# A change to a kernel

A Trainium2 kernel in raw Bass. Each change is traced through the code before it is run; then its result is given, and at the end why.

## The inputs

From the reference program:

~~~python
kernel_name = 'mk_decoder_preln_d2_seqx_r8_9af73f'
~~~

The reference program's inputs, by name, type and shape:

~~~text
x: float32 [64, 64, 128]
ctx_768: float32 [64, 64, 96]
L0_attn_W_in: float32 [512, 128]
L0_attn_conv_w: float32 [256, 1, 4]
L0_attn_conv_b: float32 [256]
L0_attn_W_x: float32 [40, 256]
L0_attn_W_dt: float32 [256, 8]
L0_attn_b_dt: float32 [256]
L0_attn_A_log: float32 [256, 16]
L0_attn_D: float32 [256]
L0_attn_W_out: float32 [128, 256]
L0_xattn_Wq: float32 [128, 128]
L0_xattn_bq: float32 [128]
L0_xattn_Wk: float32 [96, 128]
L0_xattn_bk: float32 [128]
L0_xattn_Wv: float32 [96, 128]
L0_xattn_bv: float32 [128]
L0_xattn_Wo: float32 [128, 128]
L0_xattn_bo: float32 [128]
L0_ffn_Wg: float32 [128, 8]
L0_ffn_W1: float32 [8, 128, 512]
L0_ffn_b1: float32 [8, 512]
L0_ffn_W2: float32 [8, 512, 128]
L0_ffn_b2: float32 [8, 128]
L1_attn_in_proj_weight: float32 [384, 128]
L1_attn_in_proj_bias: float32 [384]
L1_attn_out_proj_weight: float32 [128, 128]
L1_attn_out_proj_bias: float32 [128]
L1_xattn_Wq: float32 [128, 128]
L1_xattn_bq: float32 [128]
L1_xattn_Wk: float32 [96, 128]
L1_xattn_bk: float32 [128]
L1_xattn_Wv: float32 [96, 128]
L1_xattn_bv: float32 [128]
L1_xattn_Wo: float32 [128, 128]
L1_xattn_bo: float32 [128]
L1_ffn_router_w: float32 [8, 128]
L1_ffn_gate_w: float32 [8, 128, 256]
L1_ffn_gate_b: float32 [8, 256]
L1_ffn_up_w: float32 [8, 128, 256]
L1_ffn_up_b: float32 [8, 256]
L1_ffn_down_w: float32 [8, 256, 128]
L1_ffn_down_b: float32 [8, 128]
~~~

## The kernel

This version passes the check below. Parts that the changes do not touch are left out, as marked.

~~~python
import numpy as np
from contextlib import ExitStack
import concourse.bass as bass
from concourse import mybir
BATCH, SEQ, D, DC = 64, 64, 128, 96
TOKENS = BATCH * SEQ
P = 128
GROUP = 512
TILES = GROUP // P
GROUPS = TOKENS // GROUP
EXPERTS = 8
HEADS, HD = 16, 8
# ... lines 13 to 34 left out
def bc(ap, axis, n):
    ap = ap.unsqueeze(axis)
    shape = list(ap.shape)
    shape[axis] = n
    return ap.broadcast_to(shape)
# ... lines 40 to 72 left out
def layer_norm_moments(v, link, ln):
    v.tensor_tensor(ln.sum[:, :], ln.stats[:, :, 1], ln.stats[:, :, 4], ALU.add)
    v.tensor_tensor(ln.diff[:, :], ln.stats[:, :, 1], ln.stats[:, :, 4], ALU.subtract)
# ... lines 76 to 79 left out
def layer_norm_apply(v, x, ln, xn):
    for t in range(TILES):
        ins = v.tensor_scalar(xn[:, t, :], x[:, t, :], ln.mean[:, t:t + 1], ln.rstd[:, t:t + 1],
                              ALU.subtract, ALU.mult)
# ... lines 84 to 91 left out
def mamba_phase(nc, pre, w, src, x):
    N = 16
# ... lines 94 to 100 left out
    CHUNKS = 4
    PER = N // CHUNKS
    DECAYS, DBXS, STATES, SCALED = 3, 4, 3, 3
    HALF = GROUP // 2
    with ExitStack() as ctx:
# ... lines 106 to 121 left out
        xs = m.sb("xs", [P, 3, 2, GROUP])
# ... lines 123 to 125 left out
        e1 = m.sb("e1", [P, 2, GROUP])
        e1p = m.sb("e1p", [P, 2, GROUP])
        lnv = m.sb("lnv", [P, 2, GROUP])
# ... lines 129 to 131 left out
        b_sb = m.sb("b_sb", [P, N, GROUP])
        dbx = m.sb("dbx", [P, DBXS, 2, GROUP])
# ... lines 134 to 148 left out
        xs_psum, zg_ready, xs_ready = m.sem("xs_psum"), m.sem("zg_ready"), m.sem("xs_ready")
        xd_psum, low_ready, c_psum, c_ready = m.sem("xd_psum"), m.sem("low_ready"), m.sem("c_psum"), m.sem("c_ready")
        bc_ready, bc_out = m.sem("bc_ready"), m.sem("bc_out")
        b_in = [m.sem(f"b_in{i}") for i in range(CHUNKS)]
        dt_psum, abs_ready, relu_ready = m.sem("dt_psum"), m.sem("abs_ready"), m.sem("relu_ready")
        soft_link, ln_ready = m.sem("soft_link"), m.sem("ln_ready")
        err_ready, fix_ready, dt_ready, u_ready = m.sem("err_ready"), m.sem("fix_ready"), m.sem("dt_ready"), m.sem("u_ready")
        da_ready, dbx_ready, scan_done = m.sem("da_ready"), m.sem("dbx_ready"), m.sem("scan_done")
# ... lines 157 to 160 left out
        NW = 10
        def xg(g):
            return x[:, g * TILES:(g + 1) * TILES, :]
        def bank(name, g):
            first = {"xT": pM[:, 0, :], "x0": pM[:, 1, :], "x1": pT[:, 0, :, :].rearrange("p a b -> p (a b)"),
                     "xd": pT[:, 1, :, :].rearrange("p a b -> p (a b)"), "dt0": pM[:, 0, :], "dt1": pM[:, 1, :],
                     "c": pY[:, :, :].rearrange("p a b -> p (a b)"),
                     "z0": pT[:, 0, :, :].rearrange("p a b -> p (a b)"),
                     "z1": pT[:, 1, :, :].rearrange("p a b -> p (a b)")}
            side = {"xd": 0, "yB": 1, "dt0": 0, "dt1": 1, "c": 0, "z0": 1, "z1": 0, "xT": 1, "out": 0, "x0": 1, "x1": 0}
            if g == 0 and name in first:
                return first[name]
            if g == 1 and name == "xT":
                return pM[:, 0, :]
            return pM[:, side[name], :]
        @block.sync
        def _(sp):
            def load(g, n, sem):
                sp.dma_start(x[:, g * TILES:(g + n) * TILES, :],
                             src.rearrange("(n p) d -> p n d", p=P)[:, g * TILES:(g + n) * TILES, :]
                             ).then_inc(sem, 16)
            load(0, 1, x_first)
            for buf, name in ((ident, "ident"), (w_in_t, "w_in_t"), (conv_b, "conv_b"), (w_x, "w_x"),
                              (w_dt, "w_dt"), (b_dt, "b_dt"), (a_neg, "a_log"), (d_skip, "d_skip"),
                              (w_out_t, "w_out_t")):
                sp.dma_start(everything(buf), w[name if name == "ident" else f"{pre}_{name}"]).then_inc(w_in, 16)
            sp.dma_start(conv_w, w[pre + "_conv_w"].rearrange("a b c -> (a b c)").partition_broadcast(P)
                         ).then_inc(w_in, 16)
            load(1, GROUPS - 1, x_rest)
            def send_rows(g):
                sp.wait_ge(bc_ready, g + 1)
                sp.dma_start(rows_bc[g % 2], bc_sb[:, :]).then_inc(bc_out, 16)
                sp.wait_ge(bc_out, 16 * (g + 1))
            def load_b(g, i):
                reach(sp, dbx_ready, (g - 1) * N + (i + 1) * PER)
                sp.dma_start(b_sb[:, i * PER:(i + 1) * PER, :],
                             rows_bc[g % 2, i * PER:(i + 1) * PER, :].partition_broadcast(P)).then_inc(b_in[i], 16)
            sp.wait_ge(x_first, 16)
            sp.wait_ge(x_rest, 16)
            for g in range(GROUPS):
                send_rows(g)
                for i in range(CHUNKS):
                    load_b(g, i)
        @block.gpsimd
        def _(pool):
            pool.memset(ln.minus_half[:, :], -0.5).then_inc(consts, 1)
            pool.memset(xnT[:, :, 0:PAD], 0.0).then_inc(consts, 1)
            pool.memset(zeros[:, :], 0.0).then_inc(consts, 1)
            pool.wait_ge(consts, 3)
            def rstd(g):
                pool.wait_ge(var_ready, g + 1)
                pool.tensor_tensor(ln.rstd[:, :], ln.var_eps[:, :], ln.minus_half[:, :],
                                   ALU.pow).then_inc(rstd_ready, 1)
            def normalised(g):
                pool.wait_ge(rstd_ready, g + 1)
                pool.wait_ge(xT_psum, g)
                for t in range(TILES):
                    ins = pool.tensor_scalar(xn[:, t, :], xg(g)[:, t, :], ln.mean[:, t:t + 1], ln.rstd[:, t:t + 1],
                                             ALU.subtract, ALU.mult)
                ins.then_inc(xn_ready, 1)
            def soft_fix(g):
                pool.wait_ge(ln_ready, g + 1)
                pool.wait_ge(err_ready, g + 1)
                pool.tensor_tensor(lnv[:, :, :], lnv[:, :, :], e1[:, :, :], ALU.subtract).then_inc(fix_ready, 1)
            def make_u(g):
                pool.wait_ge(dt_ready, g + 1)
                pool.wait_ge(xs_ready, g + 1)
                pool.tensor_tensor(u[:, g % 2, :, :], dt[:, g % 2, :, :], xs[:, g % 3, :, :],
                                   ALU.mult).then_inc(u_ready, 1)
                pool.wait_ge(u_ready, g + 1)
            def gate(g):
                pool.wait_ge(y_used, g + 1)
                pool.wait_ge(zg_ready, g + 1)
                pool.tensor_tensor(y_sum[:, :, :], y_sum[:, :, :], z[:, g % 2, :, :], ALU.mult).then_inc(y_ready, 1)
            def times_b(k):
                g, n = k // N, k % N
                if n % PER == 0:
                    pool.wait_ge(b_in[n // PER], 16 * (g + 1))
                reach(pool, scan_done, 2 * (k - DBXS + 1))
                pool.tensor_tensor(dbx[:, k % DBXS, :, :], u[:, g % 2, :, :], bc(b_sb[:, n, :], 1, 2),
# ... lines 241 to 251 stand in the diff
                if n == 8 and c >= 1:
                    gate(c - 1)
                if n == 13 and c + 1 < GROUPS:
                    soft_fix(c + 1)
                if n == 15 and c + 1 < GROUPS:
                    make_u(c + 1)
            gate(GROUPS - 1)
        @block.vector
        def _(v):
            v.memset(pA[:, :, :, 0:1], 0.0).then_inc(a_clear, 1)
            v.wait_ge(consts, 3)
            v.wait_ge(x_first, 16)
            link = linker(v, Count(chain, 0))
            def layer_norm(g):
                if g == 1:
                    v.wait_ge(x_rest, 16)
# ... lines 268 to 273 stand in the diff
                layer_norm_apply(v, xg(g), ln, xn).then_inc(xn_ready, 1)
                v.wait_ge(xn_ready, g + 1)
            def rounding_of_1p(g):
                v.wait_ge(soft_link, 2 * g + 2)
                v.scalar_tensor_tensor(e1[:, :, :], e1p[:, :, :], -1.0, e1[:, :, :], ALU.add,
                                       ALU.subtract).then_inc(err_ready, 1)
            def make_dt(g):
                reach(v, da_ready, 2 * (g - 1) * N)
                reach(v, u_ready, g - 1)
                v.wait_ge(fix_ready, g + 1)
                v.wait_ge(relu_ready, 2 * g + 2)
                v.tensor_tensor(dt[:, g % 2, :, :], lnv[:, :, :], relu[:, :, :], ALU.add).then_inc(dt_ready, 1)
            def scan(k, half):
                v.wait_ge(da_ready, 2 * k + half + 1)
                if half == 0:
                    v.wait_ge(dbx_ready, k + 1)
                    reach(v, ta_psum, k - STATES + 1)
                    reach(v, tb_psum, k - STATES + 1)
                v.tensor_tensor_scan(h[:, k % STATES, half, :],
                                     pA[:, (2 * k + half) % DECAYS, :, :].rearrange("p b t -> p (b t)"),
                                     dbx[:, k % DBXS, half, :], 0.0, ALU.mult, ALU.add).then_inc(scan_done, 1)
            def times_c(k):
                g, n = k // N, k % N
                v.wait_ge(tb_psum, k + 1)
                v.wait_ge(c_ready, g + 1)
                reach(v, tb_used, k)
                if n == 0:
                    reach(v, yb_psum, g - 1)
                for t in range(2):
                    c_col = cT[:, g % 2, 2 + t, n:n + 1]
                    if n == 0:
                        ins = v.tensor_scalar(acc[:, g % 2, t, :], pT[:, 1, t, :], c_col, None, ALU.mult)
                    else:
                        ins = v.scalar_tensor_tensor(acc[:, g % 2, t, :], pT[:, 1, t, :], c_col, acc[:, g % 2, t, :],
                                                     ALU.mult, ALU.add)
                ins.then_inc(tb_used, 1)
            def skip_first(g):
                v.wait_ge(y_psum, (g + 1) * N)
                reach(v, o_psum, g)
                for half in range(2):
                    ins = v.scalar_tensor_tensor(y_sum[:, half, 0:HALF], xs[:, g % 3, half, 0:HALF],
                                                 d_skip[:, half:half + 1], pY[:, half, :], ALU.mult, ALU.add)
                ins.then_inc(ya_used, 1)
            def skip_last(g):
                v.wait_ge(yb_psum, g + 1)
                for half in range(2):
                    ins = v.scalar_tensor_tensor(y_sum[:, half, HALF:GROUP], xs[:, g % 3, half, HALF:GROUP],
                                                 d_skip[:, half:half + 1],
                                                 bank("yB", g)[:, half * HALF:(half + 1) * HALF], ALU.mult, ALU.add)
                ins.then_inc(y_used, 1)
            def residual(g):
                v.wait_ge(o_psum, g + 1)
                v.tensor_tensor(xg(g), bank("out", g).rearrange("p (t d) -> p t d", d=D), xg(g),
                                ALU.add).then_inc(o_done, 1)
            layer_norm(0)
            normalised(0)
            v.wait_ge(w_in, 16 * NW)
            v.tensor_tensor(w_taps[:, :, :, :], conv_w.rearrange("p (a b c) -> p a b c", a=TAPS, b=2),
                            bc(w_in_t[:, 0:2, :], 1, TAPS), ALU.mult)
            v.wait_ge(a_exp, 1)
            v.tensor_scalar(a_neg[:, :, :], a_neg[:, :, :], -1.0, None, ALU.mult).then_inc(setup, 1)
            layer_norm(1)
            normalised(1)
            rounding_of_1p(0)
            v.wait_ge(xT_psum, 2)
# ... lines 339 to 345 stand in the diff
                    skip_first(c - 1)
                if k < K:
                    scan(k, 0)
                    scan(k, 1)
                if k >= 1:
                    times_c(k - 1)
                if n == 4 and c >= 1:
                    skip_last(c - 1)
                if n == 12 and c >= 1:
                    residual(c - 1)
                if n == 1 and c + 2 < GROUPS and k < K:
                    layer_norm(c + 2)
                if c + 1 < GROUPS:
                    if n == 8:
                        rounding_of_1p(c + 1)
                    if n == 12:
                        make_dt(c + 1)
            skip_first(GROUPS - 1)
            skip_last(GROUPS - 1)
            residual(GROUPS - 1)
        @block.scalar
        def _(act):
            act.preload_act_table_set(EXP_AND_LN)
            act.wait_ge(w_in, 16 * NW)
            act.activation(a_neg[:, :, :], a_neg[:, :, :], ACT.Exp).then_inc(a_exp, 1)
            act.wait_ge(setup, 1)
            act.wait_ge(consts, 3)
            act.wait_ge(a_clear, 1)
            def copy_xT(g):
                reach(act, z_psum, 2 * g)
                reach(act, xs_psum, 2 * g)
                act.wait_ge(xT_psum, g + 1)
                act.activation(xnT[:, :, PAD:PAD + SEQ], bank("xT", g).rearrange("p (b t) -> p b t", t=SEQ),
                               ACT.Identity).then_inc(xnT_ready, 1)
            def copy_z(g, half):
                reach(act, y_ready, g - 1)
                act.wait_ge(z_psum, 2 * g + half + 1)
                act.activation(z[:, g % 2, half, :], bank(f"z{half}", g), ACT.Identity).then_inc(z_ready, 1)
            def silu_z(g):
                act.wait_ge(z_ready, 2 * g + 2)
                act.activation(z[:, g % 2, :, :], z[:, g % 2, :, :], ACT.Silu).then_inc(zg_ready, 1)
            def silu_x(g):
                reach(act, y_used, g - 2)
                reach(act, u_ready, g - 2)
                for half in range(2):
                    act.wait_ge(xs_psum, 2 * g + half + 1)
                    ins = act.activation(xs[:, g % 3, half, :], bank(f"x{half}", g), ACT.Silu,
                                         bias=conv_b[:, half:half + 1])
                ins.then_inc(xs_ready, 1)
            def copy_rows(g):
                act.wait_ge(xd_psum, g + 1)
                reach(act, dt_psum, 2 * g)
                act.activation(dt_low[:, :], bank("xd", g)[32:32 + RANK, :], ACT.Identity).then_inc(low_ready, 1)
                reach(act, bc_out, 16 * g)
                reach(act, c_psum, g)
                act.activation(bc_sb[:, :], bank("xd", g)[0:32, :], ACT.Identity).then_inc(bc_ready, 1)
            def copy_c(g):
                act.wait_ge(c_psum, g + 1)
                reach(act, tb_used, (g - 1) * N)
                act.activation(cT[:, g % 2, :, :].rearrange("p t n -> p (t n)"), bank("c", g)[:, 0:TILES * N],
                               ACT.Identity).then_inc(c_ready, 1)
                act.wait_ge(c_ready, g + 1)
            def soft_half(g, half):
                reach(act, fix_ready, g)
                reach(act, dt_ready, g)
                act.wait_ge(dt_psum, 2 * g + half + 1)
                act.activation(e1[:, half, :], bank(f"dt{half}", g), ACT.Abs, bias=b_dt[:, half:half + 1]
                               ).then_inc(abs_ready, 1)
                act.activation(relu[:, half, :], bank(f"dt{half}", g), ACT.Relu, bias=b_dt[:, half:half + 1]
                               ).then_inc(relu_ready, 1)
            def soft_exp(g):
                act.wait_ge(abs_ready, 2 * g + 2)
                act.activation(e1[:, :, :], e1[:, :, :], ACT.Exp, scale=-1.0).then_inc(soft_link, 1)
                act.wait_ge(soft_link, 2 * g + 1)
                act.activation(e1p[:, :, :], e1[:, :, :], ACT.Identity, bias=1.0).then_inc(soft_link, 1)
            def logarithm(g):
                act.wait_ge(soft_link, 2 * g + 2)
                act.activation(lnv[:, :, :], e1p[:, :, :], ACT.Ln).then_inc(ln_ready, 1)
            def decay(k, half):
                g, n = k // N, k % N
# ... lines 426 to 447 left out
            for k in range(K + 2):
                c, n = k // N, k % N
                if k < K:
                    if n == 0:
                        act.wait_ge(dt_ready, c + 1)
# ... lines 453 to 482 left out
        def _(pe):
# ... lines 484 to 493 left out
            def project_z(g, half):
                if g == 0:
                    pe.wait_ge(xs_ready, 1)
# ... lines 497 to 516 left out
            def project_bcdt(g):
                pe.wait_ge(xs_ready, g + 1)
                for half in range(2):
                    ins = pe.matmul(bank("xd", g)[0:XD, :], w_x[:, half, :], xs[:, g % 3, half, :], start=(half == 0),
# ... lines 521 to 569 left out
            def turn_sum(g):
                pe.wait_ge(tb_used, (g + 1) * N)
                if g + 2 < GROUPS:
                    pe.wait_ge(xs_ready, g + 3)
# ... lines 574 to 657 left out
def sparse_ffn_phase(nc, pre, w, src, dst, gated):
# ... lines 659 to 668 left out
    with ExitStack() as ctx:
# ... lines 670 to 707 left out
        before = m.sb("before", [1, BLOCKS])
# ... lines 709 to 827 left out
        def _(v):
            link = linker(v, Count(chain, 0))
            def layer_norm(lo, hi):
# ... lines 831 to 834 left out
                v.tensor_tensor(diff[:, lo:hi], stats[:, lo:hi, 1], stats[:, lo:hi, 4], ALU.subtract)
# ... lines 836 to 840 left out
            def normal(g):
                v.wait_ge(rstd_ready, 1 if g == 0 else 2)
                for t in range(TILES):
                    n = g * TILES + t
                    ins = v.tensor_scalar(line[:, g, 0, t, 0:D], x[:, n, :], mean[:, n:n + 1], rstd[:, n:n + 1],
                                          ALU.subtract, ALU.mult)
                ins.then_inc(xn_ready, 1)
            def choose(g):
                v.wait_ge(lg_psum, g + 1)
                lg = bank[:, L0 + g % 2, 0:TPG].rearrange("p (t e) -> p t e", e=E)
                revt = bc(rev[:, :], 1, TILES)
                oh1, oh2 = oh[:, 0, :, :], oh[:, 1, :, :]
                link(v.tensor_reduce(max1[:, :], lg, AX.X, ALU.max))
                link(v.tensor_tensor(lgs[:, g, :, :], lg, bc(max1[:, :], 2, E), ALU.subtract))
                link(v.scalar_tensor_tensor(key1[:, :, :], lgs[:, g, :, :], 0.0, revt, ALU.is_ge, ALU.mult))
                link(v.tensor_reduce(kmax1[:, :], key1[:, :, :], AX.X, ALU.max))
                link(v.tensor_tensor(oh1, key1[:, :, :], bc(kmax1[:, :], 2, E), ALU.is_equal))
                link(v.scalar_tensor_tensor(l2[:, :, :], oh1, -3e38, lgs[:, g, :, :], ALU.mult, ALU.add))
                link(v.tensor_reduce(max2[:, g, :], l2[:, :, :], AX.X, ALU.max))
                link(v.tensor_tensor(key2[:, :, :], l2[:, :, :], bc(max2[:, g, :], 2, E), ALU.is_equal))
                link(v.tensor_tensor(key2[:, :, :], key2[:, :, :], revt, ALU.mult))
                link(v.tensor_reduce(kmax2[:, :], key2[:, :, :], AX.X, ALU.max))
                link(v.tensor_tensor(oh2, key2[:, :, :], bc(kmax2[:, :], 2, E), ALU.is_equal))
# ... lines 864 to 871 left out
            def place(g):
                v.wait_ge(rank_psum, g + 1)
                rank = bank[:, R0 + g % 2, 0:TPG].rearrange("p (t e) -> p t e", e=E)
                link(v.tensor_tensor(full[:, :, :], rank, bc(region[:, :], 1, TILES), ALU.add))
                link(v.tensor_tensor(at[:, :, :, :], oh[:, :, :, :], bc(full[:, :, :], 1, 2), ALU.mult))
# ... lines 877 to 897 left out
            link(v.tensor_tensor(over[:, :, :], bc(count[:, :], 2, 16), bc(plan[0:1, 0:16], 1, E), ALU.is_gt))
            link(v.tensor_reduce(nblk[:, :], over[:, :, :], AX.X, ALU.add))
            link(v.tensor_tensor(upto[:, :, :], plan[0:1, 16:16 + E * E].rearrange("p (a b) -> p a b", b=E),
                                 bc(nblk[:, :], 1, E), ALU.mult))
            link(v.tensor_reduce(incl[:, :], upto[:, :, :], AX.X, ALU.add))
            turn = plan[0:1, 16 + E * E:16 + E * E + BLOCKS]
            link(v.tensor_tensor(past[:, :, :], bc(turn, 2, E), bc(incl[:, :], 1, BLOCKS), ALU.is_ge))
            link(v.tensor_reduce(which[:, :], past[:, :, :], AX.X, ALU.add))
            link(v.tensor_tensor(past[:, :, :], past[:, :, :], bc(nblk[:, :], 1, BLOCKS), ALU.mult))
            link(v.tensor_reduce(before[:, :], past[:, :, :], AX.X, ALU.add))
            link(v.tensor_tensor(before[:, :], turn, before[:, :], ALU.subtract))
# ... lines 909 to 932 left out
            def answer(j):
                v.wait_ge(y_psum, j + 1)
                reach(v, y_out[j % XBUFS], 16 * SUBS * (j // XBUFS))
                v.tensor_tensor(yblk[:, j % XBUFS, :, :],
                                bank[:, Y0 + j % 2, 0:BLOCK].rearrange("p (s d) -> p s d", d=D),
                                bc(wbuf[:, j % WBUFS, W1 + W2 + MM:WCAT], 1, SUBS), ALU.add).then_inc(y_done, 1)
# ... lines 939 to 992 left out
        def _(pe):
# ... lines 994 to 1007 left out
            def ranks(g):
# ... lines 1009 to 1012 left out
                pe.matmul(out, ones_bf[:, :], bc(carry_bf[:, g % 2, :], 1, TILES), start=False, stop=False)
                for t in range(TILES - 1):
                    ins = pe.matmul(out[:, t + 1:TILES, :], ones_bf[:, :],
                                    bc(both[:, g % 2, t, :], 1, TILES - 1 - t), start=False, stop=(t == TILES - 2))
# ... lines 1017 to 1082 left out
def attention_stage(nc, m, pre, w, x, bank, ident, ctxT=None, guarded=False):
# ... lines 1084 to 1113 left out
    on = m.sb("on", [P, 2, TILES, D])
# ... lines 1115 to 1208 left out
    def pool_add_bias(pool, g):
# ... lines 1210 to 1215 left out
        pool.tensor_tensor(xg(g), xg(g), bc(bias[:, :], 1, TILES), ALU.add).then_inc(xb_ready, 1)
# ... lines 1217 to 1221 left out
    def less_max(v, n):
# ... lines 1223 to 1225 left out
        if guarded:
            v.wait_ge(lim_done, n + 1)
            v.scalar_tensor_tensor(out, s, -CLAMP, bc(smax[:, n % 4, :], 2, SEQ), ALU.max,
                                   ALU.subtract).then_inc(s_used, 1)
        else:
            v.wait_ge(max_done, n + 1)
            v.tensor_tensor(out, s, bc(smax[:, n % 4, :], 2, SEQ), ALU.subtract).then_inc(s_used, 1)
# ... lines 1233 to 1235 left out
    def normalise(v, q):
# ... lines 1237 to 1242 left out
        v.tensor_tensor(on[:, g % 2, 2 * k:2 * k + 2, :].rearrange("p t (h d) -> p t h d", d=HD),
                        o[:, :, :, 0:HD], bc(rden[:, :, :], 3, HD), ALU.mult).then_inc(o_used, 1)
    def residual(v, g, link=None):
# ... lines 1246 to 1248 left out
        if guarded:
            link(ins)
            v.wait_ge(mask_ready, 1)
            ins = v.copy_predicated(xg(g).rearrange("p t d -> p (t d)"),
                                    bc(nan_mask[:, 0:1].bitcast(I32)[:, 0], 1, GROUP),
# ... lines 1254 to 1260 left out
    def vector_start(v, link, x_wait):
# ... lines 1262 to 1267 left out
        v.tensor_copy(bv_cols[:, :], bc(bv_col[:, 0], 1, P))
# ... lines 1269 to 1276 left out
    def small_constants(v):
        v.wait_ge(w_in, 16 * NW)
        v.tensor_scalar(bq_scaled[:, :], bq[:, :], SCALE, None, ALU.mult)
        v.tensor_copy(bv_cols[:, :], bc(bv_col[:, 0], 1, P))
        v.tensor_scalar(bk_masked[:, :], mask[:, :], bk[:, 0:1], None, ALU.mult).then_inc(setup, 1)
    def vector_start_guarded(v, link):
# ... lines 1283 to 1289 left out
        for g in range(GROUPS):
            reach(v, xT_psum, g - 1)
            for t in range(TILES):
                n = g * TILES + t
                ins = v.tensor_scalar(on[:, g % 2, t, :], x[:, n, :], ln.mean[:, n:n + 1], ln.rstd[:, n:n + 1],
                                      ALU.subtract, ALU.mult)
# ... lines 1296 to 1611 left out
def dispatch_stage(nc, m, pre, w, att, x, bank, ident, gated):
# ... lines 1613 to 1704 left out
    def pool_normal(pool, g):
# ... lines 1706 to 1711 left out
        for t in range(TILES):
            ins = pool.tensor_scalar(line[:, g % RING, 0, t, 0:D], xg(g)[:, t, :], ln.mean[:, t:t + 1],
                                     ln.rstd[:, t:t + 1], ALU.subtract, ALU.mult)
# ... lines 1715 to 1740 left out
    def logits_read(v, link, g):
# ... lines 1742 to 1744 left out
        v.tensor_tensor(lgs[:, g, :, :], lg, bc(max1[:, :], 2, E), ALU.subtract).then_inc(lg_read, 1)
    st.logits_read = logits_read
    def choose(v, link, g):
        revt = bc(rev[:, :], 1, TILES)
# ... lines 1749 to 1752 left out
        link(v.tensor_tensor(oh1, key1[:, :, :], bc(kmax1[:, :], 2, E), ALU.is_equal))
        link(v.scalar_tensor_tensor(l2[:, :, :], oh1, -3e38, lgs[:, g, :, :], ALU.mult, ALU.add))
        link(v.tensor_reduce(max2[:, g, :], l2[:, :, :], AX.X, ALU.max))
        link(v.tensor_tensor(key2[:, :, :], l2[:, :, :], bc(max2[:, g, :], 2, E), ALU.is_equal))
        link(v.tensor_tensor(key2[:, :, :], key2[:, :, :], revt, ALU.mult))
        link(v.tensor_reduce(kmax2[:, :], key2[:, :, :], AX.X, ALU.max))
        link(v.tensor_tensor(oh2, key2[:, :, :], bc(kmax2[:, :], 2, E), ALU.is_equal))
# ... lines 1760 to 1766 left out
    def place(v, link, g):
# ... lines 1768 to 1772 left out
        v.tensor_tensor(full[:, :, :], rank, bc(region[:, :], 1, TILES), ALU.add).then_inc(rank_read, 1)
        v.wait_ge(rank_read, g + 1)
        link(v.tensor_tensor(at[:, :, :, :], oh[:, :, :, :], bc(full[:, :, :], 1, 2), ALU.mult))
# ... lines 1776 to 1778 left out
    def vector_table(v, link):
        v.scalar_tensor_tensor(tail[:, :], region[0:1, :], FAR, count[:, :], ALU.add, ALU.add).then_inc(tail_ready, 1)
        link(v.tensor_tensor(over[:, :, :], bc(count[:, :], 2, 16), bc(plan[0:1, 0:16], 1, E), ALU.is_gt))
        link(v.tensor_reduce(nblk[:, :], over[:, :, :], AX.X, ALU.add))
        link(v.tensor_tensor(upto[:, :, :], plan[0:1, 16:16 + E * E].rearrange("p (a b) -> p a b", b=E),
                             bc(nblk[:, :], 1, E), ALU.mult))
        link(v.tensor_reduce(incl[:, :], upto[:, :, :], AX.X, ALU.add))
        turn = plan[0:1, 16 + E * E:16 + E * E + BLOCKS]
        link(v.tensor_tensor(past[:, :, :], bc(turn, 2, E), bc(incl[:, :], 1, BLOCKS), ALU.is_ge))
        link(v.tensor_reduce(which[:, :], past[:, :, :], AX.X, ALU.add))
        link(v.tensor_tensor(past[:, :, :], past[:, :, :], bc(nblk[:, :], 1, BLOCKS), ALU.mult))
        link(v.tensor_reduce(earlier[:, :], past[:, :, :], AX.X, ALU.add))
        link(v.tensor_tensor(earlier[:, :], turn, earlier[:, :], ALU.subtract))
# ... lines 1792 to 1833 left out
    def ranks(pe, g):
# ... lines 1835 to 1839 left out
        pe.matmul(out, ones_bf[:, :], bc(carry_bf[:, g % 2, :], 1, TILES), start=False, stop=False)
        for t in range(TILES - 1):
            ins = pe.matmul(out[:, t + 1:TILES, :], ones_bf[:, :],
                            bc(both[:, g % 2, t, :], 1, TILES - 1 - t), start=False, stop=(t == TILES - 2))
# ... lines 1844 to 1871 left out
def expert_stage(nc, m, pre, w, d, x, bank, ident, ya, gated, homes=None):
# ... lines 1873 to 1946 left out
    def answer(v, j):
        v.wait_ge(y_psum, j + 1)
        reach(v, y_out[j % XBUFS], 16 * SUBS * (j // XBUFS))
        v.tensor_tensor(yblk[:, j % XBUFS, :, :],
                        bank[:, Y0 + j % 2, 0:BLOCK].rearrange("p (s d) -> p s d", d=D),
                        bc(wbuf[:, j % WBUFS, W1 + W2 + MM:WCAT], 1, SUBS), ALU.add).then_inc(y_done, 1)
# ... lines 1953 to 2310 left out
~~~

## The check

Each version is built for the chip and then run in the instruction-level simulator with its race detector on. The run must end, and the outputs must be finite and agree with the reference within bounds. A version can fail by a data race, a semaphore race, a deadlock, NaN or inf, wrong values, a read of memory that it has not written, or a refusal by the build. The simulator fills memory that was never written with NaN and refuses most reads of bytes that still belong to an earlier tile.

## Change 1, to the kernel above

~~~diff
--- before.py
+++ after.py
@@ -241,11 +241,11 @@
                                    ALU.mult).then_inc(dbx_ready, 1)
             rstd(0)
             rstd(1)
-            soft_fix(0)
-            make_u(0)
+            pool.wait_ge(u_ready, 1)
             for k in range(K):
                 c, n = k // N, k % N
-                times_b(k)
+                if k != 0:
+                    times_b(k)
                 if n == 5 and c + 2 < GROUPS:
                     rstd(c + 2)
                     normalised(c + 2)
@@ -268,6 +268,17 @@
                 reach(v, xn_ready, g)
                 layer_norm_stats(v, link, xg(g), ln)
                 v.tensor_tensor(ln.var_eps[:, :], ln.m2[:, :], ln.dm2[:, :], ALU.add).then_inc(var_ready, 1)
+            def first_products():
+                v.wait_ge(ln_ready, 1)
+                v.wait_ge(err_ready, 1)
+                v.tensor_tensor(lnv[:, :, :], lnv[:, :, :], e1[:, :, :], ALU.subtract).then_inc(fix_ready, 1)
+                make_dt(0)
+                v.wait_ge(dt_ready, 1)
+                v.wait_ge(xs_ready, 1)
+                v.tensor_tensor(u[:, 0, :, :], dt[:, 0, :, :], xs[:, 0, :, :], ALU.mult).then_inc(u_ready, 1)
+                v.wait_ge(u_ready, 1)
+                v.wait_ge(b_in[0], 16)
+                v.tensor_tensor(dbx[:, 0, :, :], u[:, 0, :, :], bc(b_sb[:, 0, :], 1, 2), ALU.mult).then_inc(dbx_ready, 1)
             def normalised(g):
                 reach(v, xT_psum, g)
                 v.wait_ge(rstd_ready, g + 1)
@@ -339,7 +350,7 @@
             v.wait_ge(z_psum, 2)
             v.tensor_copy(xnT[:, :, PAD:PAD + SEQ], bank("xT", 1).rearrange("p (b t) -> p b t", t=SEQ)
                           ).then_inc(xnT_ready, 1)
-            make_dt(0)
+            first_products()
             for k in range(K + 1):
                 c, n = k // N, k % N
                 if n == 2 and c >= 1:
~~~

### Trace

1. The hunks in order.
 - Pool prologue: `soft_fix(0)` and `make_u(0)` go, and `pool.wait_ge(u_ready, 1)` comes. This touches `lnv`, `e1`, `u`, `fix_ready`, `u_ready`.
 - Pool loop: `times_b(0)` is skipped. This touches `dbx[:, 0]`, `b_sb[:, 0]`, `dbx_ready`, and the waits inside that call.
 - Vector: new `first_products()` does the subtract into `lnv`, `make_dt(0)`, the product into `u[:, 0]`, and the product into `dbx[:, 0]`. It increments `fix_ready`, `dt_ready`, `u_ready`, `dbx_ready` and waits on `b_in[0]`.
 - Vector prologue: `make_dt(0)` becomes `first_products()`.

2. Waits that leave with the removed Pool calls.
 - `soft_fix(0)` held `ln_ready` 1 and `err_ready` 1.
 - `make_u(0)` held `dt_ready` 1, `xs_ready` 1 and `u_ready` 1.
 - `times_b(0)` has g = 0, n = 0, so `if n % PER == 0: pool.wait_ge(b_in[n // PER], 16 * (g + 1))` gave `pool.wait_ge(b_in[0], 16)`. Its `reach(pool, scan_done, 2 * (0 - 4 + 1))` has target -6, already met.
 Pool now keeps only `u_ready` 1. The first two groups are covered by it, since Vector increments `u_ready` after them. The `b_in[0]` wait needs its own look.

3. Vector chain in `first_products()`. The subtract waits for `ln_ready` 1 (ACT wrote `lnv`) and `err_ready` 1 (Vector's own `rounding_of_1p(0)` wrote `e1`). It increments `fix_ready` to 1. `make_dt(0)` has reach targets `2 * (-1) * 16` and -1, both met, then waits for `fix_ready` 1 and `relu_ready` 2, and increments `dt_ready`. The `u` product waits for `dt_ready` 1 and `xs_ready` 1. The `dbx` product waits for `u_ready` 1 and `b_in[0]` 16. Each same-engine read of a fresh result thus has a completion wait, which the Trainium skill on the Vector engine demands, because its DRAIN does not make a read-after-write safe. This chain holds.

4. Are the new operands legal? `lnv`, `e1`, `dt`, `xs`, `u`, `b_sb` and `dbx` are all `m.sb` style SBUF buffers on 128 partitions where declared; the declarations of `u` and `dt` are left out, but the same operand views were used by `make_u` and `make_dt`. `bc(b_sb[:, 0, :], 1, 2)` is [128, 2, 512], matching `u[:, 0, :, :]` and `dbx[:, 0, :, :]`. Nothing here suggests a refusal.

5. Could the Vector wait for `b_in[0]` close a cycle? SP needs `bc_ready` 1, which `copy_rows(0)` on ACT gives after `xd_psum` 1, with reach targets of 0. The low part copied in the same function feeds the dt projection that Vector already waited for through `ln_ready`, and the `bc_sb` copy follows directly on ACT's queue. SP then runs `send_rows(0)` and `load_b(0, 0)`, whose reach target is `(-1) * 16 + 4`, negative. ACT's loop start `act.wait_ge(dt_ready, c + 1)` is met by `make_dt(0)` before Vector waits for `b_in[0]`. The PE lines are left out, but no printed edge leads back, so a deadlock is not visible.

6. Who guards `b_sb[:, 1, :]` for Pool at k = 1? The trip has g = 0, n = 1, n % 4 = 1, so there is no `b_in` wait. `reach(pool, scan_done, 2 * (1 - 4 + 1))` is -4, already met. The instruction reads `u[:, 0]` and `b_sb[:, 1, :]` and writes `dbx[:, 1]`. Pool's only relevant earlier wait is `u_ready` 1.
 Rows 0 to 3 of `b_sb` are written by one DMA, `b_sb[:, i * PER:(i + 1) * PER, :]` with i = 0, signalled only on `b_in[0]`. Vector increments `u_ready` before it executes `v.wait_ge(b_in[0], 16)`. So `u_ready` 1 carries no knowledge of that DMA.

7. Does another path order them? The DMA follows `bc_ready`, then a round trip through `rows_bc`, then the load. The `u` path follows `dt_low`, `dt_psum`, Abs, Exp, Ln and three Vector operations. The two branches part after `copy_rows(0)` and meet only at Vector's `b_in[0]` wait. By the Trainium skill on DMA, data is known to have landed only when the full 16 has arrived and is waited for; nothing on Pool's side learns of it.
 k = 2 (target -2) and k = 3 (target 0) are equally open. k = 4 waits for `b_in[1]` 16, a different load, and for `scan_done` 2; the latter comes from `scan(0, ·)` behind Vector's `b_in[0]` wait, so order resumes there. Three Pool reads therefore race with the DMA write. Whether stale NaN is actually read depends on timing: the long ACT and Vector chain may well let the load land first, yet no order exists.

8. `dbx_ready` now has two writers. Vector gives one increment for k = 0, Pool gives k = 1, 2, 3 with no order against it. `scan(0, 0)` does `v.wait_ge(dbx_ready, 1)`. Pool's k = 1 increment can meet this while Vector's own `dbx` product is unfinished. The wait is then also no proof for the read of `dbx[:, 0]`. This is a semaphore race, and it arises later: the unguarded Pool read issues as soon as `u_ready` reaches 1, while both increments come at completions after that.

9. Remaining shared semaphores. `fix_ready`: Pool's next increment is `soft_fix(1)` at n = 13, after k = 4 waited for `scan_done` 2, so ordered. `u_ready`: `make_u(1)` at n = 15 is likewise ordered. `load_b(1, 0)` waits for `dbx_ready` 4, and Pool's k = 4 increment follows `scan_done` 2, hence after Vector's; by then k = 1 to 3 account for the rest. `normalised(2)` at n = 5 is untouched. A middle trip, k = 16, waits for `b_in[0]` 32 as before, and the last trip is unchanged.

10. Weighing. Two faults stand: the unordered read of `b_sb[:, 1:4, :]` by Pool against the chunk 0 load, present on every schedule as a missing order, and the mixed increments of `dbx_ready`. The Pool read is met first, before either increment. NaN or an unwritten read would need the load to be late, which is less likely. Forecast: a data race on `b_sb`, with the semaphore race as the next candidate.

Verdict before the run: it fails with a data race (chance of passing: 3 in 100).

### Result

The version failed with a data race.

~~~text
RaceCondition: Single-core race (core 0)
READ(M_b_sb) without proper synchronization with prior op WRITE(M_b_sb) that updates M_b_in0 to 16, but this READ only waited on M_b_in0 >= 0. The prior op is SDMA packets on HWDGE queue of SP (qSPDynamicHW) engines 0,1,2,3,4,5,6,7,8,9,10,11,12,13,14,15 (#12 on engine 0).
Prior Instruction I-69 :  SP DMACopy wait:S[M_bc_out]>=16 out=[dt.float32@M_b_sb_set:[[8192, 128], [1, 2048]]] in=[dt.float32@M_rows_bc_set:[[0, 128], [1, 2048]]] queue=qSPDynamicHW mode=Copy oob_is_err=True cce_op=AluOpType.bypass single_packet=False ant_dge_precooked=True  update:S[M_b_in0]+=16
Current Instruction I-161 :  PL TensorTensor wait:S[M_u_ready]>=1 out=[dt.float32@M_dbx_set+1024:[[4096, 128], [1, 1024]]] in=[dt.float32@M_u_set:[[2048, 128], [1, 1024]], dt.float32@M_b_sb_set+512:[[8192, 128], [0, 2], [1, 512]]] op=AluOpType.mult  update:S[M_dbx_ready]++1
~~~

## Trying a fix

Steps 6 and 7 found it: I-161 is Pool's k = 1 read of `b_sb` at +512, behind only `M_u_ready` 1, against load I-69 raising `M_b_in0` to 16. Waiting for Vector's `dbx_ready` 1 supplies that landing and also closes step 8's mixed increments; a `b_in[0]` wait would not.

~~~diff
--- before.py
+++ after.py
@@ -242,5 +242,5 @@
             rstd(0)
             rstd(1)
-            pool.wait_ge(u_ready, 1)
+            pool.wait_ge(dbx_ready, 1)
             for k in range(K):
                 c, n = k // N, k % N
~~~

Vector raises `dbx_ready` after its waits for `u_ready` 1 and `b_in[0]` 16, so Pool inherits both orders for k = 1 to 3, and its own increments follow Vector's. Counts stay one per k, so `load_b(1, 0)` still gets its 4. The new wait adds no visible cycle, since Vector needs nothing from Pool's loop there. Left-out ACT and PE lines hold the remaining risk of a deadlock or a hidden race. Chance of passing: 90 in 100.

The patched version passed the check.

The run confirms that `pool.wait_ge(dbx_ready, 1)` leaves no race or deadlock that the check finds; the patched version was not run on a chip. It cures the fault. It gives up the overlap of Pool's k = 1 product with Vector's k = 0 product, and keeps every product that the change moved. No run tested the mixed increments of `dbx_ready` alone.

## Why change 1 failed

The deciding rule is the Trainium skill's on DMA: data has landed only once the full 16 has arrived. Before the change, the wait inside `times_b(0)` protected the next three trips as well, because Pool ran them all in order. In the failing version Pool waits, before its reads for k = 1 to 3, on nothing that implies the landing, so a chip could multiply stale rows if the load is late; whether it would be late is not run.

The trace in hindsight. Right, by the right cause. Steps 6 and 7 decided it. Recounted, the `scan_done` targets -6, -4, -2, 0 and 2 for k = 0 to 4 hold, as do the `b_in[0]` wait of 32 for k = 16 and rows 0 to 3 of the load. Step 8's second fault, Pool's increment meeting `scan(0, 0)`'s `v.wait_ge(dbx_ready, 1)`, was not reported, since the run stopped first; in the patched version Pool's increments come after the one that this wait counts. Step 5 rested partly on left-out PE lines; the passing run settles that no deadlock follows in the patched version.

To carry over. When one trip of a loop is moved to another engine, list the waits that only that trip performed and check that the engine keeping the later trips still makes them, or waits for something that implies them; a semaphore that the other engine raises before its own wait does not pass that wait on.
